# A change to a kernel

A Trainium2 kernel in raw Bass. Each change is traced through the code before it is run; then its result is given, and at the end why.

## The inputs

From the reference program:

~~~python
kernel_name = 'mk_adaln_d1_jaxref_r8_fc0b66'
~~~

The reference program's inputs, by name, type and shape:

~~~text
L0_attn_x: float32 [8, 1024, 128]
L0_attn_ln1_w: float32 [128]
L0_attn_ln1_b: float32 [128]
L0_attn_q_w: float32 [64, 128]
L0_attn_q_b: float32 [64]
L0_attn_k_w: float32 [64, 128]
L0_attn_k_b: float32 [64]
L0_attn_v_w: float32 [128, 128]
L0_attn_v_b: float32 [128]
L0_attn_o_w: float32 [128, 128]
L0_attn_o_b: float32 [128]
L0_attn_ln2_w: float32 [128]
L0_attn_ln2_b: float32 [128]
L0_attn_f1_w: float32 [512, 128]
L0_attn_f1_b: float32 [512]
L0_attn_f2_w: float32 [128, 512]
L0_attn_f2_b: float32 [128]
L0_ffn_gate_w: float32 [16, 128]
L0_ffn_gate_bias: float32 [16]
L0_ffn_w1: float32 [16, 64, 128]
L0_ffn_w2: float32 [16, 128, 64]
L0_ffn_w3: float32 [16, 64, 128]
L0_ffn_ws1: float32 [64, 128]
L0_ffn_ws2: float32 [128, 64]
L0_ffn_ws3: float32 [64, 128]
L0_c: float32 [8, 128]
L0_wmod: float32 [128, 768]
~~~

## The kernel

This version passes the check below. Parts that the changes do not touch are left out, as marked.

~~~python
from contextlib import ExitStack
import concourse.bass as bass
from concourse import mybir
F32 = mybir.dt.float32
F32R = mybir.dt.float32r
BF16 = mybir.dt.bfloat16
ALU = mybir.AluOpType
ACT = mybir.ActivationFunctionType
AX = mybir.AxisListType
P = 128
D = 128
F = 64
NSEQ = 8
STEPS = 8
TILES = 4
W = TILES * P
E = 16
NG = 4
UNITS = 8
ALLU = UNITS + 1
FC = 4
LN_EPS = 1e-5
ATTN_EPS = 1e-6
MASKED = -1e30
SENTINEL = -2e30
CHOSEN = 2e30
MLP_SLOT = 6
GF = 4
GA, SB, CB, GB = range(4)
ROW_SA, ROW_CA, ROW_GA = range(3)
def layer_kernel(nc, a):
    x_v = a["x"].rearrange("(q s t p) d -> q s p t d", q=2, s=STEPS, t=TILES)
    out_v = a["out"].rearrange("(q s t p) d -> q s p t d", q=2, s=STEPS, t=TILES)
    with ExitStack() as ctx:
        def sb(name, shape, dt=F32):
            return ctx.enter_context(nc.sbuf_tensor(name, shape, dt))
        def ps(name, shape):
            return ctx.enter_context(nc.psum_tensor(name, shape, F32))
        def sem(name):
            return ctx.enter_context(nc.semaphore(name))
# ... lines 41 to 66 left out
        w1_h = sb("w1_h", [P, ALLU, P], F32R)
        w1_l = sb("w1_l", [P, ALLU, P], F32R)
# ... lines 69 to 95 left out
        X = sb("X", [P, 2, TILES, D])
        Xo = sb("Xo", [P, 2, TILES, D])
        h2T = sb("h2T", [P, 2, W])
        h2_h = sb("h2_h", [P, 2, W], F32R)
        h2_l = sb("h2_l", [P, 2, W], F32R)
# ... lines 101 to 122 left out
        hid = sb("hid", [P, 3, W])
        hid_h = sb("hid_h", [P, 3, W], F32R)
        hid_l = sb("hid_l", [P, 3, W], F32R)
# ... lines 126 to 131 left out
        psA, psB, psC, psY = psAB[:, 0, :], psAB[:, 1, :], psCY[:, 0, :], psCY[:, 1, :]
        psR = ps("psR", [P, 2, W])
        psP = ps("psP", [P, 2, W])
        banks = [psA[:, :], psB[:, :], psC[:, :], psY[:, :], psR[:, 0, :], psR[:, 1, :], psP[:, 0, :], psP[:, 1, :]]
        def yT_of(q):
            return psY[:, :] if q else psP[:, 1, :]
        def scores_of(s, t):
            return (psAB if s == 0 and t % 2 else psP)[:, :, 0:P]
        def sums_of(s, t):
            return psCY if s == 0 and t % 2 else psR
        def nums_of(s, t):
            return sums_of(s, t)[:, :, 0:D + 1]
        def kv_of(s, t):
            return sums_of(s, t)[:, 0, D + 4:2 * D + 5]
        def u1T_bank(p, q):
            return psP[:, q, :] if p else (psA, psB)[q][:, :]
        def v_bank(p, q):
            return psP[:, q, :] if p else (psA, psB)[q][:, :]
        def qk_bank(p, q):
            return psP[:, q, :] if p > 1 else (psC[:, :], psY[:, :] if p else psR[:, 1, :])[q]
        small_in, attn_in, moe_in = sem("small_in"), sem("attn_in"), sem("moe_in")
        s_silu, s_cb, s_modr_ps, s_modr_cp, s_modc_ps, s_setup = (
            sem(n) for n in ("c_silu", "c_spread", "modr_ps", "modr_copied", "modc_ps", "setup_step"))
        s_fold_ps, s_wvo, s_vb_ps, s_modr, s_weights, s_pool0 = (
            sem(n) for n in ("fold_ps", "wvo_ready", "vbias_ps", "modr_ready", "weights_ready", "pool_consts"))
        s_whi, s_wlo, u_half = sem("moe_weights_hi"), sem("moe_weights_lo"), sem("u_second_half")
        xa_in = [sem("xa_in0"), sem("xa_in1")]
        xb_in = [sem("xb_in0"), sem("xb_in1")]
        stored = [sem("stored0"), sem("stored1")]
        st_done = {n: sem(f"stats_{n}") for n in stats}
        mv_done = {n: sem(f"mean_var_{n}") for n in stats}
        ve_done = {n: sem(f"var_eps_{n}") for n in stats}
        rstd_done = {n: sem(f"rstd_{n}") for n in stats}
        negm_done = {n: sem(f"neg_mean_{n}") for n in shift}
        shift_done = {n: sem(f"shift_{n}") for n in shift}
        names = """u_ready u_scaled h_ready hb_ready u1_ready u1T_ps u1T_ready qk_ps qk_relu qT_ready
            kT_ready v_ps v_ready kt_ps kt_ready sc_ps sc_ready num_ps den_ready rden_ready x1_ready state_sum
            state_ready u2_ready u2b_ready u2T_ps u2hi u2lo x1_gated xg_ready f1_ps gelu_done f2_ps y2_ready
            y2T_ps X_ready Xo_ready u3_ready u3b_ready u3T_ps h2_ready h2hi h2lo gate_ps tanh_done route parts_ready
            parts_ps combT_ready w1_ps w3_ps comb_ps silu_done gu_ready hid_ready hid_hi hid_lo w2_ps y_ready
            yT_ps out_ready""".split()
        S = {n: sem(n) for n in names}
        (u_ready, u_scaled, h_ready, hb_ready, u1_ready, u1T_ps, u1T_ready, qk_ps, qk_relu, qT_ready,
         kT_ready, v_ps, v_ready, kt_ps, kt_ready, sc_ps, sc_ready, num_ps, den_ready, rden_ready, x1_ready, state_sum,
         state_ready, u2_ready, u2b_ready, u2T_ps, u2hi, u2lo, x1_gated, xg_ready, f1_ps, gelu_done, f2_ps, y2_ready,
         y2T_ps, X_ready, Xo_ready, u3_ready, u3b_ready, u3T_ps, h2_ready, h2hi, h2lo, gate_ps, tanh_done, route, parts_ready,
         parts_ps, combT_ready, w1_ps, w3_ps, comb_ps, silu_done, gu_ready, hid_ready, hid_hi, hid_lo, w2_ps, y_ready,
         yT_ps, out_ready) = (S[n] for n in names)
        ROUTE = 12
        def iterations(iteration):
            iteration(None, 0, 1, 2)
            for t in range(1, STEPS - 2):
                iteration(t - 1, t, t + 1, t + 2)
            iteration(STEPS - 3, STEPS - 2, STEPS - 1, None)
            iteration(STEPS - 2, STEPS - 1, None, None)
            iteration(STEPS - 1, None, None, None)
        row_order = sorted(range(NSEQ), key=lambda b: b % (NSEQ // 2))
        def seq(s, q):
            return s // 2 + NSEQ // 2 * q
        def wide(row, n=TILES):
            return row.unsqueeze(1).to_broadcast([P, n, row.shape[-1]])
        raw_w1, raw_w3, raw_w2 = X, Xo, gu
        raw_f1 = g
        raw_sh = hid
        raw_sel = y2[:, :, :].rearrange("p q t -> p (q t)")
        raw_qk = wqk
        raw_v = o
        wmod = xg
        raw_vw, raw_owT = o[:, 0, 0, :], o[:, 0, 1, :]
# ... lines 201 to 205 left out
        SMALL = [(cT[:, :], "cT"), (flat(wmod)[:, 0:6 * D], "wmod")]
        ATTN = [(vecs[:, :], "vecs"), (f1b[:, :], "f1b"), (raw_vw, "v_w"), (raw_owT, "o_wT"), (raw_qk[:, :], "qk_wT"), (ident[:, :], "ident"),
                (causal[:, :], "causal"), (carry[:, :], "carry"), (raw_f1[:, 0, :], "f1_wT"),
                (ob_row[:, :], "o_b_row"), (gb_row[:, :], "gate_b_row")]
        MOE = [(flat(raw_w1), "w1T"), (flat(raw_w3), "w3T"), (raw_w2[:, :, :].rearrange("p a b -> p (a b)"), "w2T"),
               (raw_sh[:, 0, 0:P], "ws13T"), (raw_sh[F:P, 1, 0:P], "ws2T"), (f2[:, :, :].rearrange("p a b -> p (a b)"), "f2_wT"),
               (gate_w[:, :], "gate_wT"), (lower[:, :], "lower"), (raw_sel, "sel")]
        SPLITS = [(w[:, 0:UNITS, :].rearrange("p a b -> p (a b)"), l[:, 0:UNITS, :].rearrange("p a b -> p (a b)"), raw)
# ... lines 214 to 220 left out
            def rows_of(view, q, s):
                return view[q, bass.ds(s, 1), :, :, :].rearrange("o p t d -> (o p) t d")
            def load_x(dst, loaded, s):
                for q in range(2):
                    sp.dma_start(dst[:, q, :, :], rows_of(x_v, q, s)).then_inc(loaded[q], 16)
            def get(places, done):
                for dst, name in places:
                    sp.dma_start(dst, a[name]).then_inc(done, 16)
# ... lines 229 to 235 left out
            def iteration(c, s, p, m):
                if m is not None:
                    sp.wait_ge(u_ready, 2 * m - 1)
                    load_x(xa, xa_in, m)
                if s is not None:
                    if not (isinstance(s, int) and s == 0):
                        sp.wait_ge(xg_ready, 2 * s)
                    load_x(xb, xb_in, s)
                if c is not None:
                    for q in range(2):
                        sp.wait_ge(out_ready, 2 * c + q + 1)
                        sp.dma_start(rows_of(out_v, q, c), o[:, q, :, :]).then_inc(stored[q], 16)
                if s is not None:
                    sp.wait_ge(X_ready, 2 * s + 2)
                    sp.dma_start(Xo[:, :, :, :], X[:, :, :, :]).then_inc(Xo_ready, 16)
                if c is not None:
                    for q in range(2):
                        sp.wait_ge(stored[q], 16 * c + 16)
            iterations(iteration)
        @block.tensor
        def _(pe):
            def product(out, w_h, w_l, x_h, x_l, start=True, stop=True):
                pe.matmul(out, w_h, x_h, start=start, stop=False)
                pe.matmul(out, w_l, x_h, start=False, stop=False)
                return pe.matmul(out, w_h, x_l, start=False, stop=stop)
# ... lines 261 to 279 left out
            pe.matmul(psR[:, 0, 0:D], ln1b_sp, wvo, start=True, stop=False)
            pe.matmul(psR[:, 0, 0:D], vb_sp, raw_owT, start=False, stop=True).then_inc(s_vb_ps, 1)
            def transposes(bank, src, done):
                for t in range(TILES):
                    last = pe.transpose(bank[:, t * P:(t + 1) * P], src[:, t, :], ident[:, :])
                last.then_inc(done, 1)
            def p_transpose(p, q):
                pe.wait_ge(u1_ready, 2 * p + (q + 1 if p > 1 else 2))
                if q == 0 and p:
                    pe.wait_ge(sc_ready, TILES * p)
                transposes(u1T_bank(p, q), u1[:, q, :, :], u1T_ps)
            def p_v(p, q):
                pe.wait_ge(u1T_ready, 2 * p + (q + 1 if p > 1 else 2))
                for t in range(TILES):
                    cols = slice(t * P, (t + 1) * P)
                    last = pe.matmul(v_bank(p, q)[:, cols], u1T[:, q, cols], wv[:, :], start=True, stop=True)
                last.then_inc(v_ps, 1)
            def p_qk(p, q):
                if p > 1:
                    pe.wait_ge(v_ready, 2 * p + q + 1)
                else:
                    pe.wait_ge(u1T_ready, 2 * p + q + 1)
                pe.matmul(qk_bank(p, q), wqk[:, :], u1T[:, q, :], start=True, stop=True).then_inc(qk_ps, 1)
            def p_kt(p):
                pe.wait_ge(kT_ready, 2 * p + 2)
                if p == 1:
                    pe.wait_ge(v_ready, 4)
                for t in range(TILES):
                    last = pe.transpose(psP[:, 0, t * P:(t + 1) * P], kT[:, t * P:(t + 1) * P], ident[:, :])
                last.then_inc(kt_ps, 1)
# ... lines 310 to 352 left out
            def a_transpose2(s, q):
                pe.wait_ge(u2b_ready if q else u2_ready, s + 1)
                transposes(psR[:, q, :], un[:, q, :, :], u2T_ps)
            def a_f1(c, s, i):
# ... lines 357 to 360 left out
                if c is not None and i == 0:
                    pe.wait_ge(silu_done, 2 * ALLU * c + MLP_SLOT)
                if c is not None and i == 1:
                    pe.wait_ge(gu_ready, 2 * UNITS * c + MLP_SLOT)
                if i >= 2:
                    pe.wait_ge(gelu_done, 2 * FC * s + i - 1)
                product((psA, psB)[i % 2][:, :], f1_h[:, j, :], f1_l[:, j, :], u2T_h[:, q, :],
                        u2T_l[:, q, :]).then_inc(f1_ps, 1)
            def a_f2(s, i):
                q, j = i // FC, i % FC
                pe.wait_ge(gelu_done, 2 * FC * s + i + 1)
                pe.matmul(psR[:, q, :], f2[:, j, :], gf[:, i % GF, :], start=(j == 0), stop=(j == FC - 1)).then_inc(f2_ps, 1)
            def a_y2T(s, q):
                pe.wait_ge(y2_ready, 2 * s + q + 1)
                for t in range(TILES):
                    last = pe.transpose(psR[:, q, t * P:(t + 1) * P], y2[:, q, t * P:(t + 1) * P], ident[:, :])
                last.then_inc(y2T_ps, 1)
            def a_transpose3(s, q):
                pe.wait_ge(u3b_ready if q else u3_ready, s + 1)
                transposes(psR[:, q, :], un[:, q, :, :], u3T_ps)
            def a_gate(s):
                pe.wait_ge(h2_ready, 2 * s + 2)
                for k in range(8):
                    last = pe.matmul(psR[:, 0, k * E:(k + 1) * E], h2T[:, k // TILES, (k % TILES) * P:(k % TILES + 1) * P],
                                     gate_w[:, :], start=True, stop=True)
                last.then_inc(gate_ps, 1)
            def a_parts(s):
                pe.wait_ge(parts_ready, s + 1)
                for k in range(8):
                    last = pe.transpose(psR[:, k // TILES, (k % TILES) * P:(k % TILES + 1) * P], parts[:, k, :], ident[:, :])
                last.then_inc(parts_ps, 1)
            def c_up(c, n, s):
                q, uu = n // ALLU, n % ALLU
                if uu == 0:
                    pe.wait_ge(h2hi, 2 * c + q + 1)
                    pe.wait_ge(h2lo, 2 * c + q + 1)
                if uu == UNITS:
                    pe.wait_ge(hid_ready, 2 * ALLU * c + n)
                    product(psC[:, :], w1_h[:, uu, :], w1_l[:, uu, :], h2_h[:, q, :], h2_l[:, q, :]).then_inc(w1_ps, 1)
                    return
                first = isinstance(c, int) and c == 0 and n == 0
                if first:
                    pe.wait_ge(gelu_done, 2 * FC)
                else:
                    pe.wait_ge(silu_done, 2 * ALLU * c + n - (uu == 0))
                if n == MLP_SLOT and s is not None:
                    pe.wait_ge(gelu_done, 2 * FC * s + 2 * FC - 1)
                product(psA[:, :], w1_h[:, uu, :], w1_l[:, uu, :], h2_h[:, q, :], h2_l[:, q, :]).then_inc(w1_ps, 1)
                if not first:
                    pe.wait_ge(gu_ready, 2 * UNITS * c + UNITS * q + uu)
                if n == MLP_SLOT and s is not None:
                    pe.wait_ge(gelu_done, 2 * FC * s + 2 * FC)
                product(psB[:, :], w3_h[:, uu, :], w3_l[:, uu, :], h2_h[:, q, :], h2_l[:, q, :]).then_inc(w3_ps, 1)
            def c_comb(c, n):
                q, uu = n // ALLU, n % ALLU
                if uu == UNITS:
                    return
                if n == 0:
                    pe.wait_ge(combT_ready, c + 1)
                if n:
                    pe.wait_ge(hid_ready, 2 * ALLU * c + n)
                pe.matmul(psC[:, :], sel[:, uu, :], combT[:, q, :], start=True, stop=True).then_inc(comb_ps, 1)
            def c_down(c, n, s):
                q, uu = n // ALLU, n % ALLU
                pe.wait_ge(hid_hi, 2 * ALLU * c + n + 1)
                pe.wait_ge(hid_lo, 2 * ALLU * c + n + 1)
                if n == ALLU:
                    pe.wait_ge(y_ready, 2 * c + 1)
                if n == 0 and s is None:
                    pe.wait_ge(out_ready, 2 * c)
                rows = slice(0, P) if uu < UNITS else slice(F, P)
                product(psY[:, :], w2_h[rows, uu, :], w2_l[rows, uu, :], hid_h[rows, n % 3, :], hid_l[rows, n % 3, :],
                        start=(uu == 0), stop=(uu == UNITS)).then_inc(w2_ps, 1)
            def c_yT(c, q):
                pe.wait_ge(y_ready, 2 * c + q + 1)
                if q == 0:
                    pe.wait_ge(qk_relu, 2 * min(c + 3, STEPS) if isinstance(c, int) else 2 * c + 6)
                for t in range(TILES):
                    last = pe.transpose(yT_of(q)[:, t * P:(t + 1) * P], y[:, t * P:(t + 1) * P], ident[:, :])
                last.then_inc(yT_ps, 1)
            pe.wait_ge(s_weights, 1)
            for q in range(2):
# ... lines 443 to 447 left out
                p_v(0, q)
            pe.wait_ge(s_modr_cp, NSEQ)
            p_kt(0)
            for t in range(TILES):
                a_scores(None, 0, t)
            a_sums(0, 0)
            def iteration(c, s, p, m):
                for n in range(2 * ALLU + 2):
                    mlp = n == MLP_SLOT and s is not None
                    shared = n % ALLU == UNITS
                    if mlp:
                        if c is None:
                            pe.wait_ge(s_weights, 3)
                            pe.wait_ge(moe_in, 16 * len(MOE))
                        for i in range(2 * FC + 2):
                            if i < 2 * FC:
                                a_f1(c, s, i)
                            if c is not None and i == 1:
                                c_down(c, n - 2, s)
# ... lines 467 to 534 left out
        def _(act):
            act.wait_ge(small_in, 16 * len(SMALL))
            act.activation(silu_c[:, :], cT[:, :], ACT.Silu).then_inc(s_silu, 1)
            def normalise(dst, src, name, q):
                for t in range(TILES):
                    k = q * TILES + t
                    last = act.activation(dst[:, q, t, :], src[:, q, t, :], ACT.Identity, scale=rstd[name][:, k:k + 1],
                                          bias=shift[name][:, k:k + 1])
                return last
            def split_hi(hi, src):
                act.activation(hi, src, ACT.Copy).then_inc(s_whi, 1)
            def m_norm(m, q):
                act.wait_ge(shift_done["x"], m + 1)
                normalise(u, xa, "x", q).then_inc(u_ready, 1)
            def p_norm(p, q):
                act.wait_ge(shift_done["h"], p + 1)
                if not (isinstance(p, int) and p == 0):
                    act.wait_ge(kT_ready, 2 * p)
                    act.wait_ge(qT_ready, 2 * p)
                normalise(u1, h, "h", q).then_inc(u1_ready, 1)
            def p_u1T(p, q):
                act.wait_ge(u1T_ps, 2 * p + q + 1)
                act.activation(u1T[:, q, :], u1T_bank(p, q), ACT.Copy).then_inc(u1T_ready, 1)
            def p_exp(p, q):
                act.wait_ge(qk_ps, 2 * p + q + 1)
                act.activation(eqk[q], qk_bank(p, q), ACT.Exp, bias=bqk[:, 0:1])
            def p_relu(p, q):
                act.activation(rqk[:, q, :], qk_bank(p, q), ACT.Relu, bias=bqk[:, 0:1]).then_inc(qk_relu, 1)
            def tables_of(func):
                act.activation(warm[:, :], cT[:, 0:1], func)
            def p_kt(p):
                act.wait_ge(kt_ps, p + 1)
                act.activation(kt[:, :, :].rearrange("p t d -> p (t d)"), psP[:, 0, :], ACT.Copy).then_inc(kt_ready, 1)
            def a_norm2(s):
                act.wait_ge(shift_done["x1"], s + 1)
                normalise(un, x1, "x1", 1).then_inc(u2b_ready, 1)
            def a_norm3(s):
                act.wait_ge(shift_done["X"], s + 1)
                normalise(un, X, "X", 1).then_inc(u3b_ready, 1)
            def a_gelu(s, i):
                act.wait_ge(f1_ps, 2 * FC * s + i + 1)
                if i >= GF:
                    act.wait_ge(f2_ps, 2 * FC * s + i - GF + 1)
                act.activation(gf[:, i % GF, :], (psA, psB)[i % 2][:, :], ACT.Gelu,
                               bias=f1bias[:, i % FC:i % FC + 1]).then_inc(gelu_done, 1)
            def a_y2(s, q):
                act.wait_ge(f2_ps, 2 * FC * s + FC * q + FC)
                if s == 0:
                    act.wait_ge(s_weights, 4)
                b = seq(s, q)
                act.activation(y2[:, q, :], psR[:, q, :], ACT.Identity, scale=modc[:, GA, bass.ds(b, 1)],
                               bias=gaf2b[:, bass.ds(b, 1)]).then_inc(y2_ready, 1)
            def a_h2(s, q):
                act.wait_ge(u3T_ps, 2 * s + q + 1)
                b = seq(s, q)
                act.activation(h2T[:, q, :], psR[:, q, :], ACT.Identity, scale=modc[:, CB, bass.ds(b, 1)],
                               bias=modc[:, SB, bass.ds(b, 1)]).then_inc(h2_ready, 1)
            def a_tanh(s):
                act.wait_ge(gate_ps, s + 1)
                act.activation(th[:, :, :].rearrange("p k e -> p (k e)"), psR[:, 0, 0:8 * E], ACT.Tanh,
                               scale=0.5).then_inc(tanh_done, 1)
            def a_combT(s):
                act.wait_ge(parts_ps, s + 1)
                act.activation(combT[:, :, :], psR[:, :, :], ACT.Copy).then_inc(combT_ready, 1)
            def c_silu(c, n):
                uu = n % ALLU
                act.wait_ge(w1_ps, 2 * ALLU * c + n + 1)
                if uu < UNITS:
                    act.activation(g[:, n % 2, :], psA[:, :], ACT.Silu).then_inc(silu_done, 1)
                else:
                    act.activation(g[F:P, n % 2, :], psC[0:F, :], ACT.Silu).then_inc(silu_done, 1)
            def c_hi(c, n):
                act.wait_ge(hid_ready, 2 * ALLU * c + n + 1)
                rows = slice(0, P) if n % ALLU < UNITS else slice(F, P)
                act.activation(hid_h[rows, n % 3, :], hid[rows, n % 3, :], ACT.Copy).then_inc(hid_hi, 1)
            def c_y(c, q):
                act.wait_ge(w2_ps, 2 * ALLU * c + ALLU * q + ALLU)
                act.activation(y[:, :], psY[:, :], ACT.Copy,
                               scale=modc[:, GB, bass.ds(seq(c, q), 1)]).then_inc(y_ready, 1)
            m_norm(0, 0)
            tables_of(ACT.Exp)
            p_norm(0, 0)
            for q in range(2):
# ... lines 618 to 692 left out
        def _(pool):
# ... lines 694 to 697 left out
            def inv_std(name, s):
                pool.wait_ge(mv_done[name], s + 1)
                pool.tensor_tensor(ve[name][:, :], mv[name][:, :, 1], eps[:, :], ALU.add).then_inc(ve_done[name], 1)
                pool.tensor_tensor(negm[name][:, :], mv[name][:, :, 0], minus[:, :], ALU.mult).then_inc(negm_done[name], 1)
                pool.wait_ge(ve_done[name], s + 1)
                pool.tensor_tensor(rstd[name][:, :], ve[name][:, :], expo[:, :], ALU.pow).then_inc(rstd_done[name], 1)
                pool.wait_ge(negm_done[name], s + 1)
                pool.wait_ge(rstd_done[name], s + 1)
                pool.tensor_tensor(shift[name][:, :], negm[name][:, :], rstd[name][:, :], ALU.mult).then_inc(shift_done[name], 1)
            def modrow(r, s, q):
                row = modr[:, r, bass.ds(seq(s, q), 1), :]
                return row.to_broadcast([P, TILES, D])
            def m_scale(m, q):
                pool.wait_ge(u_ready, 2 * m + q if m else 1)
                pool.tensor_tensor(u[:, q, :, :], u[:, q, :, :], modrow(ROW_CA, m, q), ALU.mult).then_inc(u_scaled, 1)
            def m_shift(m, q):
                pool.wait_ge(u_scaled, 2 * m + q if m else 1)
                pool.tensor_tensor(h[:, q, :, :], u[:, q, :, :], modrow(ROW_SA, m, q), ALU.add).then_inc(h_ready, 1)
            def p_hb(s, p, q):
                pool.wait_ge(h_ready, 2 * p + 2)
                if s is not None:
                    pool.wait_ge(x1_ready, TILES * s + TILES)
                pool.tensor_tensor(hb[:, q, :, :], h[:, q, :, :], wide(ob_row[:, :]), ALU.add).then_inc(hb_ready, 1)
            def a_gate_x1(s, q):
                pool.wait_ge(x1_ready, TILES * s + TILES)
                pool.tensor_tensor(xg[:, q, :, :], x1[:, q, :, :], modrow(ROW_GA, s, q), ALU.mult).then_inc(x1_gated, 1)
            def a_mix(s, q):
                pool.wait_ge(x1_gated, 2 * s + q + 1)
                pool.wait_ge(xb_in[q], 16 * s + 16)
                pool.tensor_tensor(xg[:, q, :, :], xg[:, q, :, :], xb[:, q, :, :], ALU.add).then_inc(xg_ready, 1)
            def a_h2lo(s, q):
                pool.wait_ge(h2hi, 2 * s + q + 1)
                pool.tensor_tensor(h2_l[:, q, :], h2T[:, q, :], h2_h[:, q, :].bitcast(F32), ALU.subtract).then_inc(h2lo, 1)
            def c_lo(c, n):
                pool.wait_ge(hid_hi, 2 * ALLU * c + n + 1)
                pool.tensor_tensor(hid_l[:, n % 3, :], hid[:, n % 3, :], hid_h[:, n % 3, :].bitcast(F32),
                                   ALU.subtract).then_inc(hid_lo, 1)
            inv_std("x", 0)
            pool.wait_ge(s_modr, 1)
# ... lines 737 to 743 left out
            def split_lo(k):
                hi, lo, src = SPLITS[k]
                pool.wait_ge(s_whi, k + 1)
                if k:
                    pool.wait_ge(s_wlo, k)
                pool.tensor_tensor(lo, src, hi.bitcast(F32), ALU.subtract).then_inc(s_wlo, 1)
            split_lo(0)
            inv_std("x", 1)
            split_lo(1)
            for q in range(2):
                m_scale(1, q)
                m_shift(1, q)
            def iteration(c, s, p, m):
                for n in range(2 * ALLU + 2):
                    if c is not None and 1 <= n <= 2 * ALLU:
                        c_lo(c, n - 1)
                    if s is not None and n == 4:
                        inv_std("x1", s)
                    if p is not None and n == MLP_SLOT and c is not None:
                        p_hb(s, p, 0)
                        p_hb(s, p, 1)
                    if m is not None and n == MLP_SLOT and c is not None:
                        inv_std("x", m)
                    if s is not None and n == MLP_SLOT:
                        if c is None:
                            pool.wait_ge(u2_ready, 1)
                            for k in range(2, len(SPLITS)):
                                split_lo(k)
                            pool.wait_ge(s_wlo, len(SPLITS))
                            inv_std("h", 1)
                            inv_std("x", m)
                        if s in (0, 2):
                            pool.wait_ge(s_modr, NSEQ // 2 + (2 if s else 1))
                        a_gate_x1(s, 0)
                        a_mix(s, 0)
                        a_gate_x1(s, 1)
                        a_mix(s, 1)
                    if c is None and n == MLP_SLOT:
                        p_hb(s, p, 0)
                        p_hb(s, p, 1)
                    if c is None and n == 7:
                        m_scale(m, 0)
                        m_shift(m, 0)
                        m_scale(m, 1)
                    if s is not None and n == 9:
                        inv_std("X", s)
                    if c is None and n == 11:
                        m_shift(m, 1)
                    if s is not None and n == 16:
                        a_h2lo(s, 0)
                    if c is not None and n == 1:
                        a_h2lo(c, 1)
                if m is not None:
                    inv_std("h", m)
            iterations(iteration)
        @block.vector
        def _(dve):
            link = [0]
            def chain(ins):
                link[0] += 1
                ins.then_inc(s_setup, 1)
                dve.wait_ge(s_setup, link[0])
            def bn(name, src, k):
                return dve.bn_stats(stats[name][:, k, :], src)
            def aggregate(name, s):
                dve.wait_ge(st_done[name], s + 1)
                for k in range(8):
                    last = dve.bn_aggr(mv[name][:, k, :], stats[name][:, k, :])
                last.then_inc(mv_done[name], 1)
            def normalise(dst, src, name, q):
                for t in range(TILES):
                    k = q * TILES + t
                    last = dve.tensor_scalar(dst[:, q, t, :], src[:, q, t, :], mv[name][:, k, 0:1],
                                             rstd[name][:, k:k + 1], ALU.subtract, ALU.mult)
                return last
            def m_stats(m, k):
                if k % TILES == 0:
                    dve.wait_ge(xa_in[k // TILES], 16 * m + 16)
                last = bn("x", xa[:, k // TILES, k % TILES, :], k)
                if k == 7:
                    last.then_inc(st_done["x"], 1)
# ... lines 825 to 840 left out
            def p_stats(p, q, halves=None):
                dve.wait_ge(h_ready, halves or 2 * p + q + 1)
                for t in range(TILES):
                    last = bn("h", h[:, q, t, :], q * TILES + t)
                if q:
                    last.then_inc(st_done["h"], 1)
                    aggregate("h", p)
            def p_v(p, q):
                dve.wait_ge(v_ps, 2 * p + q + 1)
                dve.tensor_tensor(v1[:, q, :, 0:D], v_bank(p, q).rearrange("p (t d) -> p t d", t=TILES),
                                  wide(vb_row[:, :]), ALU.add).then_inc(v_ready, 1)
            def p_elu(p, q):
                dve.wait_ge(qk_relu, 2 * p + q + 1)
                if q == 0 and not (isinstance(p, int) and p == 0):
                    dve.wait_ge(num_ps, TILES * p)
                own = slice(F * q, F * q + F)
                for k, dst in enumerate((qT, kT)):
                    rows = slice(F * k, F * k + F)
                    dve.scalar_tensor_tensor(out=dst[own, :], in0=eqk[q][rows, :], scalar=1.0, in1=rqk[rows, q, :],
                                             op0=ALU.min, op1=ALU.add).then_inc(kT_ready if k else qT_ready, 1)
            def a_mask(s, t):
                dve.wait_ge(sc_ps, TILES * s + t + 1)
                dve.tensor_tensor(scT[:, t, :, :], scores_of(s, t), wide(causal[:, :], 2), ALU.mult).then_inc(sc_ready, 1)
            def a_x1(s, t):
                n = TILES * s + t + 1
# ... lines 866 to 881 left out
                if t == TILES - 1:
                    dve.wait_ge(state_sum, n)
                    dve.tensor_scalar(state[:, :], state[:, :], carry[:, bass.ds(s, 1)], None, ALU.mult).then_inc(state_ready, 1)
            def a_x1stats(s, t):
                dve.wait_ge(x1_ready, TILES * s + t + 1)
                for q in range(2):
                    last = bn("x1", x1[:, q, t, :], q * TILES + t)
                if t == TILES - 1:
                    last.then_inc(st_done["x1"], 1)
            def a_norm2(s):
                dve.wait_ge(rstd_done["x1"], s + 1)
                normalise(un, x1, "x1", 0).then_inc(u2_ready, 1)
            def a_u2hi(s, q):
                dve.wait_ge(u2T_ps, 2 * s + q + 1)
                dve.tensor_copy(u2T_h[:, q, :], psR[:, q, :]).then_inc(u2hi, 1)
            def a_u2lo(s, q):
                dve.wait_ge(u2hi, 2 * s + q + 1)
                dve.tensor_tensor(u2T_l[:, q, :], psR[:, q, :], u2T_h[:, q, :].bitcast(F32), ALU.subtract).then_inc(u2lo, 1)
            def a_X(s, q):
                dve.wait_ge(y2T_ps, 2 * s + q + 1)
                dve.wait_ge(xg_ready, 2 * s + q + 1)
                if q == 0 and s == 0:
                    dve.wait_ge(s_wlo, len(SPLITS))
                if q == 0 and s:
                    dve.wait_ge(Xo_ready, 16 * s)
                dve.tensor_tensor(X[:, q, :, :], psR[:, q, :].rearrange("p (t d) -> p t d", t=TILES), xg[:, q, :, :],
                                  ALU.add).then_inc(X_ready, 1)
            def a_stats3(s, q):
                dve.wait_ge(X_ready, 2 * s + q + 1)
                for t in range(TILES):
                    last = bn("X", X[:, q, t, :], q * TILES + t)
                if q:
                    last.then_inc(st_done["X"], 1)
            def a_norm3(s):
                dve.wait_ge(rstd_done["X"], s + 1)
                normalise(un, X, "X", 0).then_inc(u3_ready, 1)
            def a_h2hi(s, q):
                dve.wait_ge(h2_ready, 2 * s + q + 1)
                dve.tensor_copy(h2_h[:, q, :], h2T[:, q, :]).then_inc(h2hi, 1)
            def a_route(s, link):
                if link == 0:
# ... lines 923 to 953 left out
                elif link == 8:
                    for k in range(8):
                        last = dve.max(top[:, k, :], cand[:, k, 0:E])
                elif link == 9:
                    last = dve.memset(top[:, :, 4:8], SENTINEL)
                elif link == 10:
                    for k in range(8):
                        last = dve.match_replace(marked[:, k, :], top[:, k, :], cand[:, k, :], CHOSEN)
                elif link == 11:
                    for dst in (comb[:, :, :], parts[:, :, 0:E].bitcast(F32R)):
                        last = dve.scalar_tensor_tensor(out=dst, in0=marked[:, :, 0:E], scalar=CHOSEN / 2,
                                                        in1=score[:, :, :], op0=ALU.is_ge, op1=ALU.mult)
                else:
                    dve.tensor_tensor(parts[:, :, E:2 * E], comb[:, :, :], parts[:, :, 0:E],
                                      ALU.subtract).then_inc(parts_ready, 1)
                    return
                last.then_inc(route, 1)
            def c_gu(c, n):
                q, uu = n // ALLU, n % ALLU
                dve.wait_ge(silu_done, 2 * ALLU * c + n + 1)
                if uu == UNITS:
                    dve.tensor_tensor(hid[F:P, n % 3, :], psC[F:P, :], g[F:P, n % 2, :], ALU.mult).then_inc(hid_ready, 1)
                    return
                i = 2 * UNITS * c + UNITS * q + uu + 1
                dve.wait_ge(w3_ps, i)
                dve.tensor_tensor(gu[:, n % 2, :], psB[:, :], g[:, n % 2, :], ALU.mult).then_inc(gu_ready, 1)
            def c_hidden(c, n):
                q, uu = n // ALLU, n % ALLU
                if uu == UNITS:
                    return
                i = 2 * UNITS * c + UNITS * q + uu + 1
                dve.wait_ge(gu_ready, i)
                dve.wait_ge(comb_ps, i)
                dve.tensor_tensor(hid[:, n % 3, :], psC[:, :], gu[:, n % 2, :], ALU.mult).then_inc(hid_ready, 1)
            def c_out(c, q):
                dve.wait_ge(yT_ps, 2 * c + q + 1)
                dve.wait_ge(Xo_ready, 16 * c + 16)
                if isinstance(c, int) and c > 0:
                    dve.wait_ge(stored[q], 16 * c)
                dve.tensor_tensor(o[:, q, :, :], yT_of(q).rearrange("p (t d) -> p t d", t=TILES), Xo[:, q, :, :],
                                  ALU.add).then_inc(out_ready, 1)
            def split(hi, lo, src):
                chain(dve.tensor_copy(hi, src))
                return dve.tensor_tensor(lo, src, hi.bitcast(F32), ALU.subtract)
            def sign_of(v, sign):
                chain(dve.tensor_scalar(sign, v, 0.0, 2.0, ALU.is_ge, ALU.mult))
                chain(dve.tensor_scalar(sign, sign, 1.0, None, ALU.subtract))
            def clamp(v, sign):
                chain(dve.tensor_tensor(v, v, sign, ALU.mult))
                return dve.scalar_tensor_tensor(out=v, in0=v, scalar=0.25, in1=sign, op0=ALU.max, op1=ALU.mult)
# ... lines 1004 to 1013 left out
            def modulation_rows(pair):
                for i in (2 * pair, 2 * pair + 1):
                    b = row_order[i]
                    dve.wait_ge(s_modr_ps, i + 1)
                    dve.tensor_copy(modr[:, :, b, :], banks[b][:, 0:3 * D].rearrange("p (r d) -> p r d", r=3)).then_inc(s_modr_cp, 1)
                dve.wait_ge(s_modr_cp, 2 * pair + 2)
                for b in row_order[2 * pair:2 * pair + 2]:
                    last = dve.tensor_scalar(modr[:, ROW_CA, b, :], modr[:, ROW_CA, b, :], 1.0, None, ALU.add)
                last.then_inc(s_modr, 1)
# ... lines 1023 to 1027 left out
            dve.wait_ge(u_half, 1)
            dve.tensor_tensor(u[:, 1, :, :], u[:, 1, :, :], modrow(ROW_CA), ALU.mult).then_inc(u_half, 1)
            dve.wait_ge(u_half, 2)
            dve.tensor_tensor(h[:, 1, :, :], u[:, 1, :, :], modrow(ROW_SA), ALU.add).then_inc(h_ready, 1)
# ... lines 1032 to 1043 left out
            dve.tensor_copy(modc[:, :, :], psA[:, 0:4 * NSEQ].rearrange("p (j b) -> p j b", j=4))
            dve.tensor_scalar(wqk[:, :], wqk[:, :], vecs[:, LN1W:LN1W + 1], None, ALU.mult).then_inc(s_weights, 1)
            dve.wait_ge(rstd_done["h"], 1)
            normalise(u1, h, "h", 1).then_inc(u1_ready, 1)
            dve.wait_ge(s_vb_ps, 1)
            chain(dve.tensor_copy(vb_row[:, :], psR[:, 0, 0:D]))
            dve.tensor_scalar(wv[:, :], wvo, vecs[:, LN1W:LN1W + 1], None, ALU.mult).then_inc(s_weights, 1)
            modulation_rows(NSEQ // 2 - 1)
            sign_rows = h2T[:, :, :].rearrange("p a (b d) -> p (a b) d", d=D)
            def gate_rows(first, last):
                rows, signs = modr[:, ROW_GA, first:last, :], sign_rows[:, first:last, :]
                sign_of(rows, signs)
                return clamp(rows, signs)
# ... lines 1057 to 1070 left out
            def split_f1():
                chain(dve.tensor_scalar(raw_f1[:, 0, :], raw_f1[:, 0, :], vecs[:, LN2W:LN2W + 1], None, ALU.mult))
                split(f1_h[:, :, :].rearrange("p a b -> p (a b)"), f1_l[:, :, :].rearrange("p a b -> p (a b)"),
                      raw_f1[:, 0, :]).then_inc(s_weights, 1)
            def rest_of_setup():
                chain(dve.tensor_scalar(modc[:, CB, :], modc[:, CB, :], 1.0, None, ALU.add))
                for gate in (GA, GB):
                    sign_of(modc[:, gate, :], rank[:, 0:NSEQ])
                    chain(clamp(modc[:, gate, :], rank[:, 0:NSEQ]))
                dve.tensor_scalar(gaf2b[:, :], modc[:, GA, :], vecs[:, F2B:F2B + 1], None, ALU.mult)
                dve.wait_ge(moe_in, 16 * len(MOE))
                dve.tensor_copy(sel[:, :, :].rearrange("p u m -> p (u m)"), raw_sel).then_inc(s_weights, 1)
            route_slots = {13: (0, 3), 14: (3, 6), 15: (6, 9), 16: (9, 11), 17: (11, 13)}
            def iteration(c, s, p, m):
                for n in range(2 * ALLU + 2):
# ... lines 1086 to 1144 left out
                        p_elu(p, 0)
                        p_elu(p, 1)
                    if s is not None and n == 10:
                        a_norm3(s)
                    if c is None and n == 11:
                        p_elu(p, 0)
                        p_elu(p, 1)
                        p_v(p, 0)
                        p_v(p, 1)
                    if c is not None and n == 1:
                        a_h2hi(c, 1)
                    if s is not None and n == 12:
                        a_h2hi(s, 0)
                    if c is not None and n == 12:
                        c_out(c, 0)
                    if m is not None and n == 17:
                        p_stats(m, 0)
                    if p is not None and n == 18:
                        a_mask(p, 0)
                    if s is not None and n == 18:
                        c_gu(s, 0)
                    if m is not None and n == 18:
                        p_stats(m, 1)
                if p is not None:
                    a_mask(p, 1)
                if s is not None:
                    c_hidden(s, 0)
                if c is not None:
                    c_out(c, 1)
            iterations(iteration)
def kernel(**inputs):
    import numpy as np
    import concourse.bacc as bacc
    from concourse.bass_utils import run_bass_kernel_spmd
    def get(name):
        return np.asarray(inputs["L0_" + name])
    qT, kT = get("attn_q_w").T, get("attn_k_w").T
    vecs = [get("attn_ln1_w"), get("attn_ln1_b"), get("attn_ln2_w"), get("attn_ln2_b"),
# ... lines 1183 to 1189 left out
    arrays = {
# ... lines 1191 to 1202 left out
        "lower": np.tile((group < group[:, None]).astype(np.float32).reshape(1, -1), (P, 1)),
        "carry": np.tile((np.arange(STEPS) % 2 == 0).astype(np.float32), (P, 1)),
# ... lines 1205 to 1208 left out
    a = {n: nc.dram_tensor(f"in_{n}", v.shape, mybir.dt.from_np(v.dtype), kind="ExternalInput").ap()
# ... lines 1210 to 1212 left out
    a["out"] = nc.dram_tensor("out", arrays["x"].shape, F32, kind="ExternalOutput").ap()
# ... lines 1214 to 1217 left out
~~~

## The check

Each version is built for the chip and then run in the instruction-level simulator with its race detector on. The run must end, and the outputs must be finite and agree with the reference within bounds. A version can fail by a data race, a semaphore race, a deadlock, NaN or inf, wrong values, a read of memory that it has not written, or a refusal by the build. The simulator fills memory that was never written with NaN and refuses most reads of bytes that still belong to an earlier tile.

## Change 1, to the kernel above

~~~diff
--- before.py
+++ after.py
@@ -155,6 +155,7 @@
         s_fold_ps, s_wvo, s_vb_ps, s_modr, s_weights, s_pool0 = (
             sem(n) for n in ("fold_ps", "wvo_ready", "vbias_ps", "modr_ready", "weights_ready", "pool_consts"))
         s_whi, s_wlo, u_half = sem("moe_weights_hi"), sem("moe_weights_lo"), sem("u_second_half")
+        hid_lo_last = sem("hid_lo_last_unit")
         xa_in = [sem("xa_in0"), sem("xa_in1")]
         xb_in = [sem("xb_in0"), sem("xb_in1")]
         stored = [sem("stored0"), sem("stored1")]
@@ -188,6 +189,13 @@
         row_order = sorted(range(NSEQ), key=lambda b: b % (NSEQ // 2))
         def seq(s, q):
             return s // 2 + NSEQ // 2 * q
+        LAST = STEPS - 1
+        def unit(c, n):
+            if c == LAST and n >= ALLU:
+                return 1, (n - ALLU - 1) % ALLU
+            return n // ALLU, n % ALLU
+        def shared_bank(c, q):
+            return psR[:, q, :] if c == LAST else psC[:, :]
         def wide(row, n=TILES):
             return row.unsqueeze(1).to_broadcast([P, n, row.shape[-1]])
         raw_w1, raw_w3, raw_w2 = X, Xo, gu
@@ -390,19 +398,20 @@
                     last = pe.transpose(psR[:, k // TILES, (k % TILES) * P:(k % TILES + 1) * P], parts[:, k, :], ident[:, :])
                 last.then_inc(parts_ps, 1)
             def c_up(c, n, s):
-                q, uu = n // ALLU, n % ALLU
-                if uu == 0:
+                q, uu = unit(c, n)
+                if n % ALLU == 0:
                     pe.wait_ge(h2hi, 2 * c + q + 1)
                     pe.wait_ge(h2lo, 2 * c + q + 1)
                 if uu == UNITS:
-                    pe.wait_ge(hid_ready, 2 * ALLU * c + n)
-                    product(psC[:, :], w1_h[:, uu, :], w1_l[:, uu, :], h2_h[:, q, :], h2_l[:, q, :]).then_inc(w1_ps, 1)
+                    if c != LAST:
+                        pe.wait_ge(hid_ready, 2 * ALLU * c + n)
+                    product(shared_bank(c, q), w1_h[:, uu, :], w1_l[:, uu, :], h2_h[:, q, :], h2_l[:, q, :]).then_inc(w1_ps, 1)
                     return
                 first = isinstance(c, int) and c == 0 and n == 0
                 if first:
                     pe.wait_ge(gelu_done, 2 * FC)
                 else:
-                    pe.wait_ge(silu_done, 2 * ALLU * c + n - (uu == 0))
+                    pe.wait_ge(silu_done, 2 * ALLU * c + n - (uu == 0) - (uu == 0 and n == ALLU + 1))
                 if n == MLP_SLOT and s is not None:
                     pe.wait_ge(gelu_done, 2 * FC * s + 2 * FC - 1)
                 product(psA[:, :], w1_h[:, uu, :], w1_l[:, uu, :], h2_h[:, q, :], h2_l[:, q, :]).then_inc(w1_ps, 1)
@@ -412,25 +421,30 @@
                     pe.wait_ge(gelu_done, 2 * FC * s + 2 * FC)
                 product(psB[:, :], w3_h[:, uu, :], w3_l[:, uu, :], h2_h[:, q, :], h2_l[:, q, :]).then_inc(w3_ps, 1)
             def c_comb(c, n):
-                q, uu = n // ALLU, n % ALLU
+                q, uu = unit(c, n)
                 if uu == UNITS:
                     return
                 if n == 0:
                     pe.wait_ge(combT_ready, c + 1)
-                if n:
+                if c == LAST and n == ALLU + 1:
+                    pe.wait_ge(hid_ready, 2 * ALLU * c + UNITS)
+                elif n:
                     pe.wait_ge(hid_ready, 2 * ALLU * c + n)
                 pe.matmul(psC[:, :], sel[:, uu, :], combT[:, q, :], start=True, stop=True).then_inc(comb_ps, 1)
             def c_down(c, n, s):
-                q, uu = n // ALLU, n % ALLU
+                q, uu = unit(c, n)
                 pe.wait_ge(hid_hi, 2 * ALLU * c + n + 1)
-                pe.wait_ge(hid_lo, 2 * ALLU * c + n + 1)
+                if c == LAST and n == 2 * ALLU - 1:
+                    pe.wait_ge(hid_lo_last, 1)
+                else:
+                    pe.wait_ge(hid_lo, 2 * ALLU * c + n + 1)
                 if n == ALLU:
                     pe.wait_ge(y_ready, 2 * c + 1)
                 if n == 0 and s is None:
                     pe.wait_ge(out_ready, 2 * c)
                 rows = slice(0, P) if uu < UNITS else slice(F, P)
                 product(psY[:, :], w2_h[rows, uu, :], w2_l[rows, uu, :], hid_h[rows, n % 3, :], hid_l[rows, n % 3, :],
-                        start=(uu == 0), stop=(uu == UNITS)).then_inc(w2_ps, 1)
+                        start=(n % ALLU == 0), stop=(n % ALLU == ALLU - 1)).then_inc(w2_ps, 1)
             def c_yT(c, q):
                 pe.wait_ge(y_ready, 2 * c + q + 1)
                 if q == 0:
@@ -454,7 +468,7 @@
             def iteration(c, s, p, m):
                 for n in range(2 * ALLU + 2):
                     mlp = n == MLP_SLOT and s is not None
-                    shared = n % ALLU == UNITS
+                    shared = unit(c, n)[1] == UNITS
                     if mlp:
                         if c is None:
                             pe.wait_ge(s_weights, 3)
@@ -597,15 +611,15 @@
                 act.wait_ge(parts_ps, s + 1)
                 act.activation(combT[:, :, :], psR[:, :, :], ACT.Copy).then_inc(combT_ready, 1)
             def c_silu(c, n):
-                uu = n % ALLU
+                q, uu = unit(c, n)
                 act.wait_ge(w1_ps, 2 * ALLU * c + n + 1)
                 if uu < UNITS:
                     act.activation(g[:, n % 2, :], psA[:, :], ACT.Silu).then_inc(silu_done, 1)
                 else:
-                    act.activation(g[F:P, n % 2, :], psC[0:F, :], ACT.Silu).then_inc(silu_done, 1)
+                    act.activation(g[F:P, n % 2, :], shared_bank(c, q)[0:F, :], ACT.Silu).then_inc(silu_done, 1)
             def c_hi(c, n):
                 act.wait_ge(hid_ready, 2 * ALLU * c + n + 1)
-                rows = slice(0, P) if n % ALLU < UNITS else slice(F, P)
+                rows = slice(0, P) if unit(c, n)[1] < UNITS else slice(F, P)
                 act.activation(hid_h[rows, n % 3, :], hid[rows, n % 3, :], ACT.Copy).then_inc(hid_hi, 1)
             def c_y(c, q):
                 act.wait_ge(w2_ps, 2 * ALLU * c + ALLU * q + ALLU)
@@ -755,7 +769,7 @@
                 m_shift(1, q)
             def iteration(c, s, p, m):
                 for n in range(2 * ALLU + 2):
-                    if c is not None and 1 <= n <= 2 * ALLU:
+                    if c is not None and 1 <= n <= 2 * ALLU - (c == LAST):
                         c_lo(c, n - 1)
                     if s is not None and n == 4:
                         inv_std("x1", s)
@@ -791,7 +805,7 @@
                         m_shift(m, 1)
                     if s is not None and n == 16:
                         a_h2lo(s, 0)
-                    if c is not None and n == 1:
+                    if c is not None and n == (3 if c == LAST else 1):
                         a_h2lo(c, 1)
                 if m is not None:
                     inv_std("h", m)
@@ -968,17 +982,21 @@
                                       ALU.subtract).then_inc(parts_ready, 1)
                     return
                 last.then_inc(route, 1)
+            def c_lo(c, n):
+                dve.wait_ge(hid_hi, 2 * ALLU * c + n + 1)
+                dve.tensor_tensor(hid_l[:, n % 3, :], hid[:, n % 3, :], hid_h[:, n % 3, :].bitcast(F32),
+                                  ALU.subtract).then_inc(hid_lo_last, 1)
             def c_gu(c, n):
-                q, uu = n // ALLU, n % ALLU
+                q, uu = unit(c, n)
                 dve.wait_ge(silu_done, 2 * ALLU * c + n + 1)
                 if uu == UNITS:
-                    dve.tensor_tensor(hid[F:P, n % 3, :], psC[F:P, :], g[F:P, n % 2, :], ALU.mult).then_inc(hid_ready, 1)
+                    dve.tensor_tensor(hid[F:P, n % 3, :], shared_bank(c, q)[F:P, :], g[F:P, n % 2, :], ALU.mult).then_inc(hid_ready, 1)
                     return
                 i = 2 * UNITS * c + UNITS * q + uu + 1
                 dve.wait_ge(w3_ps, i)
                 dve.tensor_tensor(gu[:, n % 2, :], psB[:, :], g[:, n % 2, :], ALU.mult).then_inc(gu_ready, 1)
             def c_hidden(c, n):
-                q, uu = n // ALLU, n % ALLU
+                q, uu = unit(c, n)
                 if uu == UNITS:
                     return
                 i = 2 * UNITS * c + UNITS * q + uu + 1
@@ -1151,7 +1169,7 @@
                         p_elu(p, 1)
                         p_v(p, 0)
                         p_v(p, 1)
-                    if c is not None and n == 1:
+                    if c is not None and n == (2 if c == LAST else 1):
                         a_h2hi(c, 1)
                     if s is not None and n == 12:
                         a_h2hi(s, 0)
@@ -1169,6 +1187,8 @@
                     a_mask(p, 1)
                 if s is not None:
                     c_hidden(s, 0)
+                if c == LAST:
+                    c_lo(c, 2 * ALLU - 1)
                 if c is not None:
                     c_out(c, 1)
             iterations(iteration)
~~~

### Trace

1. The hunks in order.
- New semaphore `hid_lo_last`.
- `LAST`=7; `unit(c, n)` remaps n 9..17 at c=7; `shared_bank` gives `psR[:, q, :]` at c=7, else `psC`.
- `c_up`: h2 waits keyed on `n % ALLU`, shared bank, `hid_ready` wait dropped at c=7, `silu_done` constant lowered for n=10.
- `c_comb`: at n=10 the wait becomes `2*ALLU*c + UNITS`.
- `c_down`: start/stop by n; n=17 waits `hid_lo_last`.
- PE `shared`; ACT `c_silu`, `c_hi`: remapped unit and bank.
- Pool: no `c_lo` for n=17 at c=7; `a_h2lo(c,1)` moves to slot 3.
- DVE: new `c_lo`, `c_gu`/`c_hidden` remapped, `a_h2hi(c,1)` moves to slot 2, final `c_lo(c, 17)` before `c_out(c, 1)`.

2. `unit(7, n)`: n=9 gives (9-10)%9 = 8, the shared unit; n=10 gives 0; n=17 gives 7. n=0..8 are unchanged, 8 being shared. Every unit of q=1 appears once. For c below 7, or None, the old mapping stands. `iterations` passes Python integers, so `c == LAST` is a static test. The prefetches `c_gu(s, 0)` and `c_hidden(s, 0)` with s=7 use n=0, where nothing changes.

3. Is psR free at c=7? The last earlier user is `a_combT(7)`, which reads both banks. PE waits `combT_ready` 8 in `c_comb(7, 0)`, ahead of n=8. At c=7 s, p and m are None, so the printed A and P stages that use psR do not run. `c_up(8)` writes bank 0 and `c_up(9)` bank 1. `silu` reads partitions 0:64, then `c_gu` reads 64:128 after `silu_done`, so no two engines overlap on either bank. The dropped `hid_ready` wait guarded psC, which these products no longer touch.

4. Counts at c=7 (base 126 for n, 112 for units). `c_up(10)` waits `silu_done` 126+10-1-1 = 134, the silu of n=7, psA's last reader. Its w3 half waits `gu_ready` 112+8+0 = 120, the gu of n=7, psB's last reader. `c_up(11)` waits 137 (silu of n=10) and `gu_ready` 121. At n=17 it waits 143 and 127. All match.

5. `c_comb(8)` and `c_comb(9)` return. `c_comb(10)` waits `hid_ready` 134, which is n=7's hidden product, the last psC reader. `c_hidden(10)` then waits `gu_ready` and `comb_ps` 121, the ninth of this iteration in each. `c_comb(11)` waits 137, which covers n=8, 9 and 10. The two shared `c_gu` calls each add one to `hid_ready`, so the count still follows n.

6. The g slots lose protection. In the ordinary flow `c_up(n-1)`'s `gu_ready` wait covers the reader n-2. Now `silu(9)` rewrites g[F:P,1], read by `c_gu(7)`; is that read ordered? `c_up(8)` and `c_up(9)` no longer wait for it. On ACT, `c_hi(7)` waits `hid_ready` 134, and that product follows `gu_ready` for n=7. ACT is strict FIFO and its sequencer waits, so `c_hi(7)` standing before `c_silu(9)` would close the pair. The call order lies in the omitted iteration. The slot pattern is visible elsewhere: Pool runs `c_lo(c, n - 1)` at slot n, and PE runs `c_down(c, n - 2, s)` at slot 6, after waiting for silu through n=5. That fits `c_hi(n-1)` with slot n, and does not prove it.

7. The same question arises for `silu(10)` against `c_gu(8)` on g slot 0, and `silu(11)` against `c_gu(9)` on slot 1. `c_hi(8)` waits `hid_ready` 135 and `c_hi(9)` waits 136; each would precede the silu concerned under the same layout. `c_down(8)` and `c_down(9)` would add the edge if PE issues them before the next up-product. Nothing printed contradicts these orders. `silu(8)` is closed outright: PE waited `gu_ready` 119 in `c_up(7)`, covering n=6, before its n=8 product.

8. hid, hid_h and hid_l slots. `c_gu(9)` writes hid[F:P,0], previously n=6. Its chain is `silu_done` 136, `w1_ps` 136, then PE program order; by the two-slot lag `c_down(6)` has passed its hi and lo waits by then. The Trainium skill's TensorEngine page says matmuls complete in program order, so the old hid_h and hid_l reads are finished as well. Pool's full-height `c_lo(9)` subtracts old but initialised data in rows 0:64; `c_down(9)` uses only F:P.

9. Accumulation into psY: `start` at n=9 with the 64-row shared unit, `stop` at n=17. The stationary operand still gives 128 output partitions, so the first product covers the whole bank and later units add. `c_down(9)` keeps its `y_ready` 15 wait, so `c_y(7, 0)` has read psY. `w2_ps` reaches 144 for `c_y(7, 1)`.

10. Last low part: Pool stops at slot 17 with n=16. DVE's `c_lo(7, 17)` waits `hid_hi` 144 and writes hid_l slot 2 over all partitions; unit 7 needs them all. Its inputs start in one quadrant, and the fp32r output matches Pool's earlier instruction. The `hid_hi` wait also orders DVE's own read of hid after `hid_ready`. Slot 2's former reader, `c_down(14)`, precedes the n=17 products on PE. PE waits `hid_lo_last` 1, which has one increment. DVE reaches it before `c_out(7, 1)`, so the wait for `yT_ps` is not in front of it: no cycle.

11. `a_h2hi(7, 1)` at DVE slot 2 needs `h2_ready` 16, raised in iteration c=6. Pool at slot 3 waits `h2hi` 16. Before slot 9's use, PE waits both at 16, since n=9 still satisfies `n % ALLU == 0`. Moving these later does not weaken the reuse of h2_h and h2_l.

12. PE's `shared` is now true at n=8, 9 and also 18 at c=7, and false at 17. Its use is left out. Slot 18 has no up-unit. `c_down`'s waits permit placement on either side of `c_up` in slots 9 and 17 without a cycle.

13. No fault follows from the printed lines. The riskiest access is `silu(9)` writing g[F:P,1] after `c_gu(7)`; `act.wait_ge(hid_ready, 2 * ALLU * c + n + 1)` in `c_hi` closes it, provided `c_hi(7)` is issued first as the slot layout suggests. The forecast is a pass, with a data race on g as the chief remaining risk.

Verdict before the run: it passes the check (chance of passing: 80 in 100).

### Result

The version passed the check. It also gave the right result on a Trainium2 chip.

## Why change 1 passed

A near version failed with a semaphore race:

~~~text
SemaphoreRace: DVE (I-8552) increments semaphore 204:hid_lo from 143 to 144 and is not ordered after PE (I-3862)'s wait for it >= 142, which can be met by Pool (I-5801) (incremented it to 142) and also by this update: on hardware the wait may pass after either.
~~~

From that version to this one:

~~~diff
--- before.py
+++ after.py
@@ -156,4 +156,5 @@
             sem(n) for n in ("fold_ps", "wvo_ready", "vbias_ps", "modr_ready", "weights_ready", "pool_consts"))
         s_whi, s_wlo, u_half = sem("moe_weights_hi"), sem("moe_weights_lo"), sem("u_second_half")
+        hid_lo_last = sem("hid_lo_last_unit")
         xa_in = [sem("xa_in0"), sem("xa_in1")]
         xb_in = [sem("xb_in0"), sem("xb_in1")]
@@ -434,5 +435,8 @@
                 q, uu = unit(c, n)
                 pe.wait_ge(hid_hi, 2 * ALLU * c + n + 1)
-                pe.wait_ge(hid_lo, 2 * ALLU * c + n + 1)
+                if c == LAST and n == 2 * ALLU - 1:
+                    pe.wait_ge(hid_lo_last, 1)
+                else:
+                    pe.wait_ge(hid_lo, 2 * ALLU * c + n + 1)
                 if n == ALLU:
                     pe.wait_ge(y_ready, 2 * c + 1)
@@ -982,5 +986,5 @@
                 dve.wait_ge(hid_hi, 2 * ALLU * c + n + 1)
                 dve.tensor_tensor(hid_l[:, n % 3, :], hid[:, n % 3, :], hid_h[:, n % 3, :].bitcast(F32),
-                                  ALU.subtract).then_inc(hid_lo, 1)
+                                  ALU.subtract).then_inc(hid_lo_last, 1)
             def c_gu(c, n):
                 q, uu = unit(c, n)
~~~

The easiest place to break is the last low part, which moves from Pool to DVE: `c_lo(c, 2 * ALLU - 1)` at c=7. The near version kept `then_inc(hid_lo, 1)` there. Pool's calls for n=0..16 take `hid_lo` from 126 to 143, and DVE's makes 144, as the message says. The PE wait for 142 is 126+15+1, so it is likely `c_down(7, 15)`.

DVE's step waits only for `hid_hi` 144. That chain reaches back to PE's products for n=17. Nothing in it shows that PE has passed the wait for 142, or that Pool has made the increments which that wait counts; likely PE issues `c_down(7, 15)` after those products, though that part of the iteration is left out. An increment from a second engine could then help meet a wait meant for Pool's count. The deciding rule, taken from the message, is that an increment which could also meet a wait that another engine's increment meets must be ordered after that wait or after the increments that the wait counted.

The passing version gives DVE's step `then_inc(hid_lo_last, 1)`, and only `c_down(7, 17)` waits on it, with `pe.wait_ge(hid_lo_last, 1)`. It has one increment and one waiter. All of `hid_lo` now comes from Pool, as in the kernel before the change, where one engine's count protected these waits.

The trace in hindsight. The forecast was right. Step 10 decided it with `hid_lo_last` 1, "which has one increment", but it never asked why `hid_lo` could not serve; step 13 named the write of g as the riskiest access instead. Recounted: 134 and 120 for `c_up(10)`, 137 for `c_comb(11)`, 144 for the last `hid_hi`, 16 for the h2 waits. Steps 6, 7, 8 and 12, and the claim in step 10 about `c_down(14)`, rested on the left-out iteration. The race-free run settles for the simulator the g slots, the hid slots and PE's `shared` order. The chip result shows right values there.

To carry over. When one step of a counted series moves to another engine, check whether its increment is ordered, for every earlier wait on the shared semaphore that it could help meet, after that wait or after the increments that the wait counted. A separate semaphore with its own single waiter removes that question.
